# A change to a kernel

A Trainium2 kernel in Tile. Each change is traced through the code before it is run; then its result is given, and at the end why.

## The kernel

This version passes the check below.

~~~python
from collections import deque
from contextlib import ExitStack
from functools import partial
import concourse.bass as bass
import concourse.tile as tile
from concourse import mybir
from concourse.masks import make_identity
from concourse._compat import with_exitstack
F32 = mybir.dt.float32
U16 = mybir.dt.uint16
AF = mybir.ActivationFunctionType
ALU = mybir.AluOpType
AX = mybir.AxisListType
PSUM = bass.MemoryType.PSUM
DRAM = bass.MemoryType.DRAM
@with_exitstack
def tile_conv_knn_mamba(ctx: ExitStack, tc: tile.TileContext, w: dict, out: bass.AP):
    nc = tc.nc
    x = w["x"]
    NB, C, H, W = x.shape
    L = H * W
    WS = 8
    NN = WS * WS
    K = 9
    KO = K - 1
    NQ = H // WS
    NW = W // WS
    NP = NW // 2
    Q = 512
    QH = Q // 2
    QJ = Q // 128
    O = w["L0_conv_ew"].shape[1]
    NS = w["L1_conv_A_log"].shape[2]
    R = w["L1_conv_dt_w"].shape[1]
    D = w["L1_conv_dt_w"].shape[2]
    NL = w["L1_conv_ln_g"].shape[0]
    NT = w["L1_conv_conv_w"].shape[1]
    HALO = NT - 1
    CB = 64
    NB3 = D // CB
    NPR = NS // 2
    EPS = 1e-5
    assert C == 96 and O == 2 * C and D == 2 * C and WS * W == Q and D == 128 + CB and NN == CB
    const = ctx.enter_context(tc.tile_pool(name="const", bufs=1))
    dram1 = ctx.enter_context(tc.tile_pool(name="dram1", bufs=1, space=DRAM))
    dram = ctx.enter_context(tc.tile_pool(name="dram", bufs=3, space=DRAM))
    ident = const.tile([128, 128], F32, name="ident")
    make_identity(nc, ident)
    cmat = const.tile([C, C], F32, name="cmat")
    nc.vector.tensor_scalar(cmat, ident[:C, :C], -1.0 / C, None, ALU.add)
    node = const.tile([NN, 1], F32, name="node")
    nc.gpsimd.iota(node, pattern=[[0, 1]], base=0, channel_multiplier=1, allow_small_or_imprecise_dtypes=True)
    neg1 = const.tile([128, 1], F32, name="neg1")
    nc.vector.memset(neg1, -1.0)
    eps_t = const.tile([128, 1], F32, name="eps_t")
    nc.vector.memset(eps_t, EPS)
    NOH = 2
    ohs = []
    for i in range(NOH):
        oh = const.tile([128, 2, NN, KO], F32, name=f"oh{i}")
        for j in range(2):
            nc.vector.tensor_copy(
                oh[NN:128, j], ident[NN:128, NN:128].unsqueeze(2).to_broadcast([NN, NN, KO])
            )
        ohs.append(oh)
    NHS = 2
    own = const.tile([NN + 1, NN], F32, name="own")
    nc.vector.memset(own, -0.5)
    nc.vector.tensor_copy(own[:NN], ident[:NN, :NN])
    hss = []
    for i in range(NHS):
        hs = const.tile([NN + 1, NW, NN], F32, name=f"hs{i}")
        nc.vector.tensor_scalar(hs[:NN], ident[:NN, :NN].unsqueeze(1).to_broadcast([NN, NW, NN]), -1e30, None, ALU.mult)
        hss.append(hs)
    def load(name, shape, src):
        t = const.tile(shape, F32, name=name)
        nc.sync.dma_start(out=t, in_=src)
        return t
    def column(name, key, n=1):
        src = w[key].rearrange("(n p o) -> p n o", n=n, o=1)
        return load(name, [C, n, 1], src)
    def compact(name, src):
        t = const.tile([128, 2], F32, name=name)
        src = src.rearrange("(p o) -> p o", o=1)
        nc.sync.dma_start(out=t[:, 0:1], in_=src[:128])
        for h in range(2):
            nc.sync.dma_start(out=t[h * CB : (h + 1) * CB, 1:2], in_=src[128:])
        return t
    def rows(name, src, n):
        t = const.tile([128, 3, n], F32, name=name)
        nc.vector.memset(t, 0.0)
        nc.sync.dma_start(out=t[:, 0, :], in_=src[:128])
        for h in range(2):
            nc.sync.dma_start(out=t[h * CB : (h + 1) * CB, 1 + h, :], in_=src[128:])
        return t
    fc1T = load("fc1T", [C, C], w["L0_conv_fc1_w"])
    fc1_b, fc1_s, fc1_t = (column(f"fc1_{k}", f"L0_conv_fc1_{k}") for k in "bst")
    ewT = load("ewT", [C, 2, O], w["L0_conv_ew"].rearrange("(j p) o -> p j o", p=C))
    e_b, e_s, e_t = (compact(f"e{k}", w[f"L0_conv_e{k}"]) for k in "bst")
    fc2T = rows("fc2T", w["L0_conv_fc2_w"], C)
    fc2_b, fc2_s, fc2_t = (column(f"fc2_{k}", f"L0_conv_fc2_{k}") for k in "bst")
    srow = load("fc2_srow", [128, C], w["L0_conv_fc2_s"].unsqueeze(0).to_broadcast([128, C]))
    nc.vector.tensor_tensor(fc2T, fc2T, srow.unsqueeze(1).to_broadcast([128, 3, C]), ALU.mult)
    for bb, ss, tt in ((fc1_b, fc1_s, fc1_t), (e_b, e_s, e_t), (fc2_b, fc2_s, fc2_t)):
        nc.vector.tensor_tensor(bb, bb, ss, ALU.mult)
        nc.vector.tensor_tensor(bb, bb, tt, ALU.add)
    ewd = const.tile([C, O], F32, name="ewd")
    nc.vector.tensor_tensor(ewd, ewT[:, 0, :], ewT[:, 1, :], ALU.subtract)
    ew1 = ewT[:, 0, :]
    ew2 = ewT[:, 1, :]
    dup = ident.rearrange("p (h c) -> p h c", h=2)
    fold = const.tile([128, CB], F32, name="fold")
    nc.vector.tensor_tensor(fold, dup[:, 0], dup[:, 1], ALU.add)
    bsel = const.tile([R + 2 * NS + 1, NPR, 128], F32, name="bsel")
    nc.vector.tensor_copy(
        bsel.rearrange("k p (h c) -> k (p h) c", h=2),
        ident[: R + 2 * NS + 1, R : R + NS].unsqueeze(2).to_broadcast([R + 2 * NS + 1, NS, CB]),
    )
    ones_c = const.tile([C, 1], F32, name="ones_c")
    nc.vector.memset(ones_c, 1.0)
    mhalf = const.tile([128, QJ], F32, name="mhalf")
    nc.vector.memset(mhalf, -0.5)
    NHN = 2
    hns = []
    for i in range(NHN):
        t = const.tile([C + 1, HALO + Q], F32, name=f"hn{i}")
        nc.vector.memset(t, 1.0)
        hns.append(t)
    dbls = []
    for i in range(2):
        t = const.tile([R + 2 * NS + 1, Q], F32, name=f"dbl{i}")
        nc.vector.memset(t, 1.0)
        dbls.append(t)
    conv_in, z_in, conv_b, xproj, dt_w, a_neg, dp_diag, out_w = ([] for _ in range(8))
    with tc.tile_pool(name="setup", bufs=2) as sp, tc.tile_pool(name="setup_ps", bufs=2, space=PSUM) as spp:
        for i in range(NL):
            iw = sp.tile([C, 2 * D], F32, tag="iw", name=f"in_w{i}")
            nc.sync.dma_start(out=iw, in_=w["L1_conv_in_w"][i])
            g = sp.tile([C, 1], F32, tag="g", name=f"g{i}")
            nc.sync.dma_start(out=g, in_=w["L1_conv_ln_g"][i].rearrange("(p o) -> p o", o=1))
            lb = sp.tile([C, C + 1], F32, tag="lb", name=f"lb{i}")
            nc.vector.memset(lb, 0.0)
            nc.sync.dma_start(out=lb[:, C : C + 1], in_=w["L1_conv_ln_b"][i].rearrange("(p o) -> p o", o=1))
            gw = sp.tile([C, 2 * D], F32, tag="gw", name=f"gw{i}")
            nc.vector.tensor_scalar(gw, iw, g, None, ALU.mult)
            cm = sp.tile([C, C + 1], F32, tag="cm", name=f"cm{i}")
            nc.vector.memset(cm, 0.0)
            nc.vector.tensor_copy(cm[:, :C], cmat)
            pb = spp.tile([C + 1, 2 * D], F32, tag="pb", name=f"pb{i}")
            nc.tensor.matmul(pb, lhsT=cm, rhs=gw, start=True, stop=False)
            nc.tensor.matmul(pb, lhsT=lb, rhs=iw, start=False, stop=True)
            wz = const.tile([C + 1, D], F32, name=f"z_in{i}")
            nc.vector.tensor_copy(wz, pb[:, D:])
            z_in.append(wz)
            cw = sp.tile([C + 1, NT, D], F32, tag="cw", name=f"cw{i}")
            nc.sync.dma_start(
                out=cw.rearrange("p k d -> p (k d)"),
                in_=w["L1_conv_conv_w"][i].rearrange("k d -> (k d)").unsqueeze(0).to_broadcast([C + 1, NT * D]),
            )
            wc = const.tile([C + 1, NT, D], F32, name=f"conv_in{i}")
            nc.vector.tensor_tensor(wc, cw, pb[:, :D].unsqueeze(1).to_broadcast([C + 1, NT, D]), ALU.mult)
            conv_in.append(wc)
            conv_b.append(compact(f"conv_b{i}", w["L1_conv_conv_b"][i]))
            xproj.append(rows(f"xproj{i}", w["L1_conv_xproj_w"][i], R + 2 * NS))
            out_w.append(rows(f"out_w{i}", w["L1_conv_out_w"][i], C))
            dw = const.tile([R + 2 * NS + 1, D], F32, name=f"dt_w{i}")
            nc.vector.memset(dw, 0.0)
            nc.sync.dma_start(out=dw[:R], in_=w["L1_conv_dt_w"][i])
            nc.sync.dma_start(out=dw[R + 2 * NS :], in_=w["L1_conv_dt_b"][i].rearrange("(o d) -> o d", o=1))
            dt_w.append(dw)
            an = const.tile([128, NB3, NPR], F32, name=f"a{i}")
            for k in range(NB3):
                for h in range(2):
                    nc.sync.dma_start(
                        out=an[h * CB : (h + 1) * CB, k, :],
                        in_=w["L1_conv_A_log"][i].rearrange("(k c) (n h) -> h k c n", c=CB, h=2)[h, k],
                    )
            nc.scalar.activation(an, an, AF.Exp)
            nc.vector.tensor_scalar(an, an, -1.0, None, ALU.mult)
            a_neg.append(an)
            dp = compact(f"dp{i}", w["L1_conv_Dp"][i])
            dd = const.tile([128, 2, 128], F32, name=f"dp_diag{i}")
            for j in range(2):
                nc.vector.tensor_scalar(dd[:, j, :], ident, dp[:, j : j + 1], None, ALU.mult)
            dp_diag.append(dd)
    gpT = load("gpT", [C, C], w["L1_conv_gp_w"])
    gp_b = column("gp_b", "L1_conv_gp_b")
    fusT = load("fusT", [C, 2, C], w["L1_conv_fus_w"].rearrange("(j p) o -> p j o", p=C))
    fus_b = column("fus_b", "L1_conv_fus_b")
    bn_g = column("bn_g", "L1_conv_bn_g")
    bn_b = column("bn_b", "L1_conv_bn_b")
    stats = const.tile([C, NB * NQ, nc.vector.BN_STATS_DIM], F32, name="stats")
    x1_d = [dram1.tile([C, L], F32, name=f"x1_d{b}") for b in range(NB)]
    o_d = [dram1.tile([C, L], F32, name=f"o_d{b}") for b in range(NB)]
    main = ExitStack()
    pr = main.enter_context(tc.tile_pool(name="ring", bufs=2))
    pb = main.enter_context(tc.tile_pool(name="ps_b", bufs=1, space=PSUM))
    pd = main.enter_context(tc.tile_pool(name="ps_d", bufs=3, space=PSUM))
    py = main.enter_context(tc.tile_pool(name="ps_y", bufs=1, space=PSUM))
    pm = main.enter_context(tc.tile_pool(name="ps_m", bufs=2, space=PSUM))
    seqs = {}
    between = deque()
    NDA = 12
    TABLE = object()
    means = {}
    gcs = {}
    NSEQ = 13
    def half(h):
        return slice(h * CB, (h + 1) * CB)
    closing, opening = [], []
    def apart(products, use):
        closing.append((products, use))
    def close_steps():
        while closing:
            products, use = closing.pop(0)
            opening.append(partial(use, products()))
    def open_steps():
        while opening:
            opening.pop(0)()
    def by_pixel(src, name):
        ps = pm.tile([128, QJ], F32, tag="mm", name=name)
        for j in range(QJ):
            nc.tensor.matmul(
                ps[:, j : j + 1],
                lhsT=src.rearrange("c (p j) -> c j p", j=QJ)[:, j, :],
                rhs=ones_c,
                start=True,
                stop=True,
            )
        return ps
    nodes_of = {}
    chosen_of = {}
    def nearest(b, q):
        nm = f"{b}_{q}"
        xr = pr.tile([C, Q], F32, tag="seq", name=f"x_{nm}", bufs=NSEQ)
        seqs[b, q] = xr
        nc.sync.dma_start(out=xr, in_=x[b].rearrange("c h w -> c (h w)")[:, bass.ts(q, Q)])
        yield
        yield
        pf = pm.tile([C, Q], F32, tag="mm", name=f"pf_{nm}")
        nc.tensor.matmul(pf, lhsT=fc1T, rhs=xr, start=True, stop=True)
        y = pr.tile([C, Q], F32, tag="y0", name=f"y_{nm}")
        nodes_of[b, q] = y
        nc.scalar.activation(
            y.rearrange("p (w r c) -> p r w c", w=NW, r=WS),
            pf.rearrange("p (r w c) -> p r w c", r=WS, w=NW),
            AF.Identity,
            bias=fc1_b[:, 0, :],
            scale=fc1_s[:, 0, :],
        )
        yield
        sq = pr.tile([C, Q], F32, tag="sq", name=f"sq_{nm}")
        nc.gpsimd.tensor_tensor(sq, y, y, ALU.mult)
        yield
        r4 = pr.tile([128, 2, QJ], F32, tag="r4", name=f"r4_{nm}")
        def clamped(ps):
            nc.vector.tensor_scalar(r4[:, 0], ps, 1e-24, None, ALU.max)
            nc.vector.tensor_copy(r4[:, 1], ps)
        apart(partial(by_pixel, sq, f"ss_{nm}"), clamped)
        yield
        nc.gpsimd.tensor_tensor(r4[:, 0], r4[:, 0], mhalf, ALU.pow)
        nc.gpsimd.tensor_tensor(r4[:, 1], r4[:, 1], r4[:, 0], ALU.mult)
        nc.gpsimd.tensor_tensor(r4[:, 1], r4[:, 1], r4[:, 0], ALU.mult)
        yield
        r4_d = dram.tile([2, Q], F32, tag="r4_d", name=f"r4d_{nm}")
        nc.sync.dma_start(out=r4_d.rearrange("t (p j) -> p t j", j=QJ), in_=r4[:, 0:2])
        rn = pr.tile([C, Q], F32, tag="rs", name=f"rn_{nm}")
        nc.sync.dma_start(out=rn, in_=r4_d[0:1, :].to_broadcast([C, Q]))
        hs = hss[(b * NQ + q) % NHS]
        nc.sync.dma_start(out=hs[NN : NN + 1].rearrange("o w j -> o (w j)"), in_=r4_d[1:2, :])
        yield
        yield
        yield
        xn = pr.tile([C, Q], F32, tag="xn", name=f"xn_{nm}", bufs=1)
        nc.gpsimd.tensor_tensor(xn, y, rn, ALU.mult)
        yield
        sc = pm.tile([128, NP, NN], F32, tag="mm", name=f"sc_{nm}")
        hs4 = hs.rearrange("k (p h) j -> k p h j", h=2)
        for h in range(2):
            nc.tensor.matmul(sc[half(h)], lhsT=own, rhs=hs4[:, :, h, :], start=True, stop=False)
            for p in range(NP):
                nodes = xn[:, bass.ts(2 * p + h, NN)]
                nc.tensor.matmul(sc[half(h), p, :], lhsT=nodes, rhs=nodes, start=False, stop=(p == NP - 1))
        scs = pr.tile([128, NP, NN], F32, tag="scs", name=f"scs_{nm}", bufs=1)
        nc.scalar.copy(scs, sc)
        yield
        idx = pr.tile([128, NP, KO], U16, tag="idx", name=f"idx_{nm}")
        for p in range(NP):
            m1 = pr.tile([128, KO], F32, tag="m1", name=f"m1_{nm}_{p}")
            nc.vector.max(m1, scs[:, p, :])
            nc.vector.max_index(idx[:, p, :], m1, scs[:, p, :])
            if p % 2:
                yield
        idx_d = dram.tile([NP, 128, KO], U16, tag="idx_d", name=f"idxd_{nm}")
        nc.sync.dma_start(out=idx_d.rearrange("p i k -> i p k"), in_=idx)
        chosen_of[b, q] = idx_d
    def edges(b, q):
        nm = f"{b}_{q}"
        y = nodes_of.pop((b, q))
        idx_d = chosen_of.pop((b, q))
        hqa = pr.tile([128, Q], F32, tag="hqa", name=f"hqa_{nm}", bufs=1)
        hqb = pr.tile([128, QH], F32, tag="hqb", name=f"hqb_{nm}", bufs=1)
        hqa4 = hqa.rearrange("p (r w c) -> p w r c", r=WS, w=NW)
        hqb4 = hqb.rearrange("p (r w c) -> p w r c", r=WS, w=NP)
        for hf in range(2):
            idb = pr.tile([NN, NP, NN * KO], U16, tag="idb", name=f"idb_{nm}_{hf}", bufs=1)
            nc.sync.dma_start(
                out=idb.rearrange("j w n -> j (w n)"),
                in_=idx_d.rearrange("(s p) i k -> s (p i k)", s=2)[hf : hf + 1].to_broadcast([NN, NP * NN * KO]),
            )
            yield
            yield
            vus = []
            for p in range(2):
                oh = ohs[p]
                used = pr.tile([NN, 1], F32, tag="used", name=f"used_{nm}_{hf}_{p}")
                nc.vector.tensor_scalar(
                    oh[0:NN].rearrange("j w i k -> j w (i k)"),
                    idb[:, 2 * p : 2 * p + 2, :],
                    node,
                    0.0,
                    ALU.is_equal,
                    ALU.add,
                    accum_out=used,
                )
                pv = pm.tile([128, 2, O], F32, tag="mm", name=f"pv_{nm}_{hf}_{p}")
                for h in range(2):
                    nodes = y[:, bass.ts(4 * hf + 2 * p + h, NN)]
                    nc.tensor.matmul(pv[0:NN, h, :], lhsT=nodes, rhs=ew2, start=True, stop=True)
                    nc.tensor.matmul(pv[NN:128, h, :], lhsT=nodes, rhs=ewd, start=True, stop=True)
                vu = pr.tile([128, 2, O], F32, tag="vu", name=f"vu_{nm}_{hf}_{p}")
                nc.scalar.copy(vu, pv)
                vus.append(vu)
                yield
            for p in range(2):
                ohw = [ohs[p][:, h].rearrange("j i k -> j (i k)") for h in range(2)]
                for part in range(3):
                    t = pm.tile([128, Q], F32, tag="mm", name=f"t_{nm}_{hf}_{p}_{part}")
                    if part < 2:
                        nc.tensor.matmul(t, lhsT=vus[p][:, part, :128], rhs=ohw[part], start=True, stop=True)
                    else:
                        for h in range(2):
                            nc.tensor.matmul(
                                t[half(h)], lhsT=vus[p][:, h, 128:], rhs=ohw[h], start=True, stop=True
                            )
                    g = pr.tile([128, Q], F32, tag="da", name=f"g_{nm}_{hf}_{p}_{part}", bufs=NDA)
                    j = part // 2
                    nc.scalar.activation(g, t, AF.Gelu, bias=e_b[:, j : j + 1], scale=e_s[:, j : j + 1])
                    w2 = 2 * hf + p
                    between.append(
                        partial(
                            nc.vector.tensor_reduce,
                            hqb4[:, w2] if part == 2 else hqa4[:, 2 * w2 + part],
                            g.rearrange("p (r c k) -> p r c k", r=WS, k=KO),
                            AX.X,
                            ALU.max,
                        )
                    )
                if p == 0:
                    yield TABLE
            if hf == 0:
                t = pm.tile([128, Q], F32, tag="mm", name=f"ta_{nm}")
                nc.tensor.matmul(t, lhsT=ew1[:, :128], rhs=y, start=True, stop=True)
                sa = pr.tile([128, Q], F32, tag="sa", name=f"sa_{nm}", bufs=1)
                nc.scalar.activation(
                    sa.rearrange("p (r w c) -> p r w c", r=WS, w=NW),
                    t.rearrange("p (w r c) -> p r w c", r=WS, w=NW),
                    AF.Gelu,
                    bias=e_b[:, 0:1],
                    scale=e_s[:, 0:1],
                )
                t = pm.tile([128, QH], F32, tag="mm", name=f"tb_{nm}")
                y4 = y.rearrange("c (p h i) -> c h p i", h=2, i=NN)
                for h in range(2):
                    nc.tensor.matmul(t[half(h)], lhsT=ew1[:, 128:], rhs=y4[:, h], start=True, stop=True)
                sb = pr.tile([128, QH], F32, tag="sb", name=f"sb_{nm}", bufs=1)
                nc.scalar.activation(
                    sb.rearrange("p (r w c) -> p r w c", r=WS, w=NP),
                    t.rearrange("p (w r c) -> p r w c", r=WS, w=NP),
                    AF.Gelu,
                    bias=e_b[:, 1:2],
                    scale=e_s[:, 1:2],
                )
            nc.scalar.preload_act_table_set("natural_log_exp_and_others")
            yield
            if hf == 0:
                yield
                yield
        yield
        yield
        nc.vector.tensor_tensor(hqa, hqa, sa, ALU.max)
        nc.vector.tensor_tensor(hqb, hqb, sb, ALU.max)
        yield
        xr = seqs[b, q]
        def product():
            pf = pm.tile([C, Q], F32, tag="mm", name=f"pf2_{nm}")
            nc.tensor.matmul(pf, lhsT=fc2T[:, 0, :], rhs=hqa, start=True, stop=False)
            pf4 = pf.rearrange("o (r p h c) -> o h r p c", r=WS, h=2, c=WS)
            for h in range(2):
                nc.tensor.matmul(
                    pf4[:, h],
                    lhsT=fc2T[:, 1 + h, :],
                    rhs=hqb.rearrange("k (r p c) -> k r p c", r=WS, c=WS),
                    start=False,
                    stop=(h == 1),
                )
            return pf
        apart(product, lambda pf: nc.vector.scalar_tensor_tensor(xr, pf, fc2_b[:, 0, :], xr, ALU.add, ALU.add))
        yield
        nc.sync.dma_start(out=x1_d[b][:, bass.ts(q, Q)], in_=xr)
        if q == 0:
            means[b] = pr.tile([C, NQ], F32, tag="mean", name=f"mean_{b}")
        nc.vector.reduce_sum(means[b][:, q : q + 1], xr, AX.X)
        yield
    def pooled(b):
        mean = pr.tile([C, 1], F32, tag="mean1", name=f"mean1_{b}")
        nc.vector.reduce_sum(mean, means.pop(b), AX.X)
        yield
        pg = pm.tile([C, 1], F32, tag="mm", name=f"pg_{b}")
        nc.tensor.matmul(pg, lhsT=gpT, rhs=mean, start=True, stop=True)
        yield
        gp = pr.tile([C, 1], F32, tag="gp", name=f"gp_{b}")
        nc.scalar.activation(gp, pg, AF.Relu, bias=gp_b[:, 0, :], scale=1.0 / L)
        yield
        gc = pr.tile([C, 1], F32, tag="gc", name=f"gc_{b}")
        def product():
            ps = pm.tile([C, 1], F32, tag="mm", name=f"pg2_{b}")
            nc.tensor.matmul(ps, lhsT=fusT[:, 1, :], rhs=gp, start=True, stop=True)
            return ps
        apart(product, lambda ps: nc.vector.tensor_tensor(gc, ps, fus_b[:, 0, :], ALU.add))
        yield
        gcs[b] = gc
    items = [(b, i, k) for b in range(NB) for i in range(NL) for k in range(NQ)]
    NI = len(items)
    made = {}
    def norm(n):
        b, i, k = items[n]
        nm = f"{b}_{i}_{k}"
        seq = seqs[b, k]
        hn = hns[n % NHN]
        if k == 0:
            nc.gpsimd.memset(hn[:, :HALO], 0.0)
        else:
            nc.gpsimd.tensor_copy(hn[:, :HALO], hns[(n - 1) % NHN][:, Q:])
        pc = pm.tile([C, Q], F32, tag="mm", name=f"pc_{nm}")
        nc.tensor.matmul(pc, lhsT=cmat, rhs=seq, start=True, stop=True)
        sq = pr.tile([C, Q], F32, tag="sq", name=f"sqv_{nm}")
        nc.scalar.activation(sq, pc, AF.Square)
        yield
        v4 = pr.tile([128, QJ], F32, tag="v4", name=f"v4_{nm}")
        apart(
            partial(by_pixel, sq, f"pvar_{nm}"),
            lambda ps: nc.vector.tensor_scalar(v4, ps, 1.0 / C, EPS, ALU.mult, ALU.add),
        )
        yield
        nc.gpsimd.tensor_tensor(v4, v4, mhalf, ALU.pow)
        yield
        rs_d = dram.tile([128, QJ], F32, tag="rs_d", name=f"rsd_{nm}")
        nc.sync.dma_start(out=rs_d, in_=v4)
        rs = pr.tile([C, Q], F32, tag="rs", name=f"rs_{nm}")
        nc.sync.dma_start(out=rs, in_=rs_d.rearrange("p j -> (p j)").unsqueeze(0).to_broadcast([C, Q]))
        yield
        yield
        nc.gpsimd.tensor_tensor(hn[:C, HALO:], seq, rs, ALU.mult)
    def prelude(n):
        b, i, k = items[n]
        nm = f"{b}_{i}_{k}"
        hn = hns[n % NHN]
        xc = pr.tile([128, Q + QH], F32, tag="xc", name=f"xc_{nm}")
        z = pr.tile([128, Q + QH], F32, tag="z", name=f"z_{nm}", bufs=3)
        def project(wt, taps, part, out, bias):
            ps = pm.tile([128, QH if part else Q], F32, tag="mm", name=f"pj{part}_{nm}_{taps}")
            for t in range(taps):
                off = HALO + 1 - taps + t
                if part == 0:
                    nc.tensor.matmul(
                        ps, lhsT=wt[:, t, :128], rhs=hn[:, off : off + Q], start=(t == 0), stop=(t == taps - 1)
                    )
                    continue
                for h in range(2):
                    nc.tensor.matmul(
                        ps[half(h)],
                        lhsT=wt[:, t, 128:],
                        rhs=hn[:, off + h * QH : off + (h + 1) * QH],
                        start=(t == 0),
                        stop=(t == taps - 1),
                    )
            nc.scalar.activation(out[:, Q:] if part else out[:, :Q], ps, AF.Silu, bias=bias)
        project(conv_in[i], NT, 0, xc, conv_b[i][:, 0:1])
        yield TABLE
        project(conv_in[i], NT, 1, xc, conv_b[i][:, 1:2])
        for part in range(2):
            project(z_in[i].unsqueeze(1), 1, part, z, 0.0)
        nc.scalar.preload_act_table_set("natural_log_exp_and_others")
        yield
        yield
        dbl = dbls[n % 2]
        ps = pm.tile([R + 2 * NS, Q], F32, tag="mm", name=f"pd_{nm}")
        nc.tensor.matmul(ps, lhsT=xproj[i][:, 0, :], rhs=xc[:, :Q], start=True, stop=False)
        for h in range(2):
            nc.tensor.matmul(
                ps[:, bass.ts(h, QH)], lhsT=xproj[i][:, 1 + h, :], rhs=xc[:, Q:], start=False, stop=(h == 1)
            )
        nc.scalar.copy(dbl[: R + 2 * NS], ps)
        yield
        c_d = dram.tile([NS, Q], F32, tag="c_d", name=f"cd_{nm}")
        nc.sync.dma_start(out=c_d, in_=dbl[R + NS : R + 2 * NS, :])
        e = pr.tile([128, Q + QH], F32, tag="e", name=f"e_{nm}", bufs=1)
        rl = pr.tile([128, Q + QH], F32, tag="rl", name=f"rl_{nm}", bufs=1)
        va = pm.tile([128, Q], F32, tag="mm", name=f"pdta_{nm}")
        nc.tensor.matmul(va, lhsT=dt_w[i][:, :128], rhs=dbl, start=True, stop=True)
        vb = pm.tile([128, QH], F32, tag="mm", name=f"pdtb_{nm}")
        for h in range(2):
            nc.tensor.matmul(
                vb[half(h)], lhsT=dt_w[i][:, 128:], rhs=dbl[:, bass.ts(h, QH)], start=True, stop=True
            )
        for v, cols in ((va, slice(0, Q)), (vb, slice(Q, Q + QH))):
            nc.scalar.activation(e[:, cols], v, AF.Abs)
            nc.scalar.activation(rl[:, cols], v, AF.Relu)
        nc.scalar.activation(e, e, AF.Exp, scale=-1.0)
        s1 = pr.tile([128, Q + QH], F32, tag="s1", name=f"s1_{nm}", bufs=1)
        nc.scalar.activation(s1, e, AF.Identity, bias=1.0)
        ln = pr.tile([128, Q + QH], F32, tag="ln", name=f"ln_{nm}", bufs=1)
        nc.scalar.activation(ln, s1, AF.Ln)
        nc.scalar.activation(s1, s1, AF.Identity, bias=neg1)
        yield
        nc.gpsimd.tensor_tensor(e, e, s1, ALU.subtract)
        nc.gpsimd.tensor_tensor(ln, ln, e, ALU.add)
        yield
        nc.gpsimd.tensor_tensor(ln, ln, rl, ALU.add)
        nc.gpsimd.tensor_tensor(s1, ln, xc, ALU.mult)
        yield
        pairs = []
        for what, src in (("delta", ln), ("u", s1)):
            t = pr.tile([128, NB3, Q], F32, tag=what, name=f"{what}_{nm}")
            for h in range(2):
                for k in range(2):
                    nc.sync.dma_start(out=t[half(h), k, :], in_=src[half(k), :Q])
                for k in range(2):
                    nc.sync.dma_start(out=t[half(h), 2, bass.ts(k, QH)], in_=src[half(k), Q:])
            pairs.append(t)
        made[n] = (xc, z, dbl, c_d, *pairs)
    def chosen(n, p):
        b, i, k = items[n]
        nm = f"{b}_{i}_{k}_{p}"
        _, _, _, c_d, delta, _ = made[n]
        ct = pr.tile([128, Q], F32, tag="ct", name=f"ct_{nm}", bufs=4)
        for h in range(2):
            nc.sync.dma_start(out=ct[half(h)], in_=c_d[2 * p + h : 2 * p + h + 1, :].to_broadcast([CB, Q]))
        das = []
        for c in range(NB3):
            da = pr.tile([128, Q], F32, tag="da", name=f"da_{nm}_{c}", bufs=NDA)
            nc.scalar.activation(da, delta[:, c, :], AF.Exp, scale=a_neg[i][:, c, p : p + 1])
            das.append(da)
        return ct, das
    def bcast(n, p):
        bt = pb.tile([128, Q], F32, tag="bt", name=f"bt_{n}_{p}")
        nc.tensor.matmul(bt, lhsT=bsel[:, p, :], rhs=made[n][2], start=True, stop=True)
        return bt
    def times_b(n, p, c, bt):
        db = pd.tile([128, Q], F32, tag="db", name=f"db_{n}_{p}_{c}")
        nc.vector.tensor_tensor(db, made[n][5][:, c, :], bt, ALU.mult)
        return db
    def folded(n, p, hb, y):
        i = items[n][1]
        xc = made[n][0]
        if p == 0:
            nc.tensor.matmul(y[0], lhsT=dp_diag[i][:, 0, :], rhs=xc[:, :Q], start=True, stop=False)
            nc.tensor.matmul(y[1], lhsT=dp_diag[i][:, 1, :], rhs=xc[:, Q:], start=True, stop=False)
        for h in range(2):
            nc.tensor.matmul(y[0][half(h)], lhsT=fold, rhs=hb[:, h, :], start=False, stop=(p == NPR - 1))
        for h in range(2):
            nc.tensor.matmul(
                y[1][half(h)], lhsT=fold, rhs=hb[:, 2, bass.ts(h, QH)], start=False, stop=(p == NPR - 1)
            )
    def gate(n, y):
        z = made[n][1]
        nc.vector.tensor_tensor(z[:, :Q], z[:, :Q], y[0], ALU.mult)
        nc.vector.tensor_tensor(z[:, Q:], z[:, Q:], y[1], ALU.mult)
    def tail(n):
        b, i, k = items[n]
        nm = f"{b}_{i}_{k}"
        seq = seqs[b, k]
        z = made[n][1]
        def product():
            po = pm.tile([C, Q], F32, tag="mm", name=f"pow_{nm}")
            nc.tensor.matmul(po, lhsT=out_w[i][:, 0, :], rhs=z[:, :Q], start=True, stop=False)
            for h in range(2):
                nc.tensor.matmul(
                    po[:, bass.ts(h, QH)], lhsT=out_w[i][:, 1 + h, :], rhs=z[:, Q:], start=False, stop=(h == 1)
                )
            return po
        apart(product, lambda po: nc.vector.tensor_tensor(seq, seq, po, ALU.add))
        del made[n]
        if i == NL - 1:
            yield
            po = pm.tile([C, Q], F32, tag="mm", name=f"po_{nm}")
            nc.tensor.matmul(po, lhsT=fusT[:, 0, :], rhs=seq, start=True, stop=True)
            o = pr.tile([C, Q], F32, tag="o", name=f"o_{nm}", bufs=1)
            nc.scalar.activation(o, po, AF.Identity, bias=gcs[b])
            yield
            nc.vector.bn_stats(stats[:, b * NQ + k, :], o)
            nc.sync.dma_start(out=o_d[b][:, bass.ts(k, Q)], in_=o)
    def drain(*several):
        several = list(several)
        while several:
            open_steps()
            several = [g for g in several if next(g, several) is not several]
            close_steps()
            while between:
                between.popleft()()
        open_steps()
    main.enter_context(tc.manual_schedule())
    drain(nearest(0, 0))
    for q in range(NQ):
        drain(*([nearest(0, q + 1)] if q + 1 < NQ else []), edges(0, q))
    for n in range(3):
        drain(norm(n))
        if n < 2:
            drain(prelude(n))
    AHEAD = 2
    order = [(n, p) for n in range(NI) for p in range(NPR)]
    coming = deque(order)
    soon = {}
    def ahead():
        if coming:
            t = coming.popleft()
            soon[t] = chosen(*t)
    for _ in range(AHEAD):
        ahead()
    bt = bcast(*order[0])
    first = times_b(*order[0], 0, bt)
    going = []
    held = False
    state = y = behind = None
    near_row = NQ
    edge_row = NQ
    for m, (n, p) in enumerate(order):
        b, i, k = items[n]
        nm = f"{b}_{i}_{k}"
        after = order[m + 1] if m + 1 < len(order) else None
        if n % 2 == 1 and p == 5 and near_row < NB * NQ:
            going.append(nearest(*divmod(near_row, NQ)))
            near_row += 1
        if n > 1 and n % 2 == 1 and p == 6 and edge_row < NB * NQ:
            going.append(edges(*divmod(edge_row, NQ)))
            edge_row += 1
        if p == 0 and k == 0:
            state = pr.tile([128, NPR, NB3], F32, tag="state", name=f"state_{nm}")
        if p == 0 and i == 0 and k == 4:
            going.append(pooled(b))
        if p == 3 and n + 3 < NI:
            going.insert(0, norm(n + 3))
        if p == 5 and n + 2 < NI:
            going.insert(0, prelude(n + 2))
        ct, das = soon.pop((n, p))
        dbs = [first, times_b(n, p, 1, bt), times_b(n, p, 2, bt)]
        if after is not None:
            bt = bcast(*after)
        if p == 0 and behind is not None:
            folded(*behind, y)
        hb = pr.tile([128, NB3, Q], F32, tag="hb", name=f"hb_{nm}_{p}", bufs=3)
        for c in range(NB3):
            if c == 1:
                if p == 1 and n:
                    gate(n - 1, y)
                    going.append(tail(n - 1))
                open_steps()
                if not held:
                    ahead()
                held = False
                still = []
                for steps in going:
                    step = next(steps, going)
                    held = held or step is TABLE
                    if step is not going:
                        still.append(steps)
                going = still
                close_steps()
            if c == 2 and after is not None:
                first = times_b(*after, 0, bt)
            nc.vector.tensor_tensor_scan(
                hb[:, c, :], das[c], dbs[c], state[:, p, c : c + 1] if k else 0.0, ALU.mult, ALU.add
            )
            if between and p not in (0, 1):
                between.popleft()()
        if p and behind is not None:
            if p == 1:
                y = [
                    py.tile([128, Q], F32, tag="ya", name=f"ya_{nm}"),
                    py.tile([128, QH], F32, tag="yb", name=f"yb_{nm}"),
                ]
            folded(*behind, y)
        if k + 1 < NQ:
            nc.gpsimd.tensor_copy(state[:, p, :].unsqueeze(2), hb[:, :, Q - 1 : Q])
        nc.gpsimd.tensor_tensor(hb, hb, ct.unsqueeze(1).to_broadcast([128, NB3, Q]), ALU.mult)
        behind = (n, p, hb)
        while not held and len(soon) < AHEAD and coming:
            ahead()
    folded(*behind, y)
    gate(NI - 1, y)
    drain(tail(NI - 1))
    main.close()
    mv = const.tile([C, nc.vector.BN_AGGR_DIM], F32, name="mv")
    nc.vector.bn_aggr(mv, stats.rearrange("p n s -> p (n s)"))
    gain = const.tile([C, 1], F32, name="gain")
    nc.scalar.activation(gain, mv[:, 1:2], AF.Sqrt, bias=eps_t[:C])
    nc.vector.reciprocal(gain, gain)
    nc.vector.tensor_tensor(gain, gain, bn_g[:, 0, :], ALU.mult)
    shift = const.tile([C, 1], F32, name="shift")
    nc.vector.tensor_tensor(shift, mv[:, 0:1], gain, ALU.mult)
    nc.vector.tensor_tensor(shift, bn_b[:, 0, :], shift, ALU.subtract)
    F = L // 2
    with tc.tile_pool(name="bn", bufs=3) as pn:
        for b in range(NB):
            for h in range(2):
                cols = bass.ts(h, F)
                o = pn.tile([C, F], F32, tag="o", name=f"bo_{b}_{h}")
                nc.sync.dma_start(out=o, in_=o_d[b][:, cols])
                r = pn.tile([C, F], F32, tag="r", name=f"br_{b}_{h}")
                nc.sync.dma_start(out=r, in_=x1_d[b][:, cols])
                nc.scalar.activation(o, o, AF.Identity, bias=shift, scale=gain)
                nc.vector.tensor_tensor(o, o, r, ALU.add)
                nc.scalar.dma_start(out=out[b].rearrange("c h w -> c (h w)")[:, cols], in_=o)
_SWAPPED = ("L1_conv_conv_w",)
_TRANSPOSED = ("L0_conv_fc1_w", "L0_conv_ew", "L0_conv_fc2_w", "L1_conv_gp_w", "L1_conv_fus_w")
def kernel(**inputs):
    import numpy as np
    import concourse.bacc as bacc
    from concourse.bass_utils import run_bass_kernel_spmd
    nc = bacc.Bacc("TRN2", target_bir_lowering=False, num_devices=1)
    arrays, aps = {}, {}
    for name, a in inputs.items():
        a = np.asarray(a)
        a = np.swapaxes(a, 1, 2) if name in _SWAPPED else a.T if name in _TRANSPOSED else a
        a = np.ascontiguousarray(a)
        arrays[f"in_{name}"] = a
        aps[name] = nc.dram_tensor(f"in_{name}", a.shape, mybir.dt.from_np(a.dtype), kind="ExternalInput").ap()
    out = nc.dram_tensor("out", arrays["in_x"].shape, F32, kind="ExternalOutput").ap()
    with tile.TileContext(nc) as tc:
        tile_conv_knn_mamba(tc, aps, out)
    r = run_bass_kernel_spmd(nc, [arrays], core_ids=[0])
    return r.results[0]["out"]
~~~

## The check

Each version is built for the chip and then run in the instruction-level simulator with its race detector on. The run must end, and the outputs must be finite and agree with the reference within bounds. A version can fail by a data race, a semaphore race, a deadlock, NaN or inf, wrong values, a read of memory that it has not written, or a refusal by the build. The simulator fills memory that was never written with NaN and refuses most reads of bytes that still belong to an earlier tile. Tile gives a tile its slot at its first write; tiles of one tag take their slots in the order in which the code first writes them, while other ready work may be reordered; a deadlock over slots is found when the kernel is built. The race detector takes semaphore waits and drains, with what follows from them, as order. Queue order serves between TensorE's matmuls and transposes, except in the row-tile case below; on another engine it does not order a compute instruction's write after an earlier compute instruction's read, whatever the distance. It also counts as data races, when nothing orders them, two engines on one PSUM bank and 32-partition quadrant, reads included; two matmuls from different row tiles of one tiling mode into one bank and quadrant; and two Pool instructions in which different Q7 cores both read or both write the same 16 partitions, the cores being counted from each operand's start partition. A wait on an engine's compute instruction covers its earlier compute instructions. Most reads of SBUF or PSUM bytes last written under another tensor's name are refused, padding included.

## Change 1, to the kernel above

~~~diff
--- before.py
+++ after.py
@@ -200,6 +200,7 @@
     pm = main.enter_context(tc.tile_pool(name="ps_m", bufs=2, space=PSUM))
     seqs = {}
     between = deque()
+    later = []
     NDA = 12
     TABLE = object()
     means = {}
@@ -347,7 +348,7 @@
                     j = part // 2
                     nc.scalar.activation(g, t, AF.Gelu, bias=e_b[:, j : j + 1], scale=e_s[:, j : j + 1])
                     w2 = 2 * hf + p
-                    between.append(
+                    later.append(
                         partial(
                             nc.vector.tensor_reduce,
                             hqb4[:, w2] if part == 2 else hqa4[:, 2 * w2 + part],
@@ -564,14 +565,14 @@
     def folded(n, p, hb, y):
         i = items[n][1]
         xc = made[n][0]
-        if p == 0:
-            nc.tensor.matmul(y[0], lhsT=dp_diag[i][:, 0, :], rhs=xc[:, :Q], start=True, stop=False)
-            nc.tensor.matmul(y[1], lhsT=dp_diag[i][:, 1, :], rhs=xc[:, Q:], start=True, stop=False)
+        if p == 3:
+            nc.tensor.matmul(y[0], lhsT=dp_diag[i][:, 0, :], rhs=xc[:, :Q], start=False, stop=False)
+            nc.tensor.matmul(y[1], lhsT=dp_diag[i][:, 1, :], rhs=xc[:, Q:], start=False, stop=False)
         for h in range(2):
-            nc.tensor.matmul(y[0][half(h)], lhsT=fold, rhs=hb[:, h, :], start=False, stop=(p == NPR - 1))
+            nc.tensor.matmul(y[0][half(h)], lhsT=fold, rhs=hb[:, h, :], start=(p == 0), stop=(p == NPR - 1))
         for h in range(2):
             nc.tensor.matmul(
-                y[1][half(h)], lhsT=fold, rhs=hb[:, 2, bass.ts(h, QH)], start=False, stop=(p == NPR - 1)
+                y[1][half(h)], lhsT=fold, rhs=hb[:, 2, bass.ts(h, QH)], start=(p == 0), stop=(p == NPR - 1)
             )
     def gate(n, y):
         z = made[n][1]
@@ -594,6 +595,8 @@
         del made[n]
         if i == NL - 1:
             yield
+            yield
+            yield
             po = pm.tile([C, Q], F32, tag="mm", name=f"po_{nm}")
             nc.tensor.matmul(po, lhsT=fusT[:, 0, :], rhs=seq, start=True, stop=True)
             o = pr.tile([C, Q], F32, tag="o", name=f"o_{nm}", bufs=1)
@@ -607,8 +610,8 @@
             open_steps()
             several = [g for g in several if next(g, several) is not several]
             close_steps()
-            while between:
-                between.popleft()()
+            while later:
+                later.pop(0)()
         open_steps()
     main.enter_context(tc.manual_schedule())
     drain(nearest(0, 0))
@@ -645,11 +648,13 @@
         if n > 1 and n % 2 == 1 and p == 6 and edge_row < NB * NQ:
             going.append(edges(*divmod(edge_row, NQ)))
             edge_row += 1
+        between.extend(later)
+        later.clear()
         if p == 0 and k == 0:
             state = pr.tile([128, NPR, NB3], F32, tag="state", name=f"state_{nm}")
         if p == 0 and i == 0 and k == 4:
             going.append(pooled(b))
-        if p == 3 and n + 3 < NI:
+        if p == 7 and n + 3 < NI:
             going.insert(0, norm(n + 3))
         if p == 5 and n + 2 < NI:
             going.insert(0, prelude(n + 2))
@@ -664,6 +669,7 @@
             if c == 1:
                 if p == 1 and n:
                     gate(n - 1, y)
+                if p == 4 and n:
                     going.append(tail(n - 1))
                 open_steps()
                 if not held:
~~~

### Trace

1. Hunks in order.
 - A list `later` is added.
 - The gelu reductions (`hqa4`/`hqb4` from the `g` tiles, tag `da`, 12 slots) go to `later`, not `between`.
 - In `folded`, the `dp_diag` matmuls move from p == 0 to p == 3 with `start=False`, and the `fold` matmuls get `start=(p == 0)` (banks `ya`, `yb`).
 - `tail` gains two bare yields before `po`.
 - `drain` empties `later` instead of `between`.
 - Each trip of the main loop moves `later` into `between`.
 - `norm(n + 3)` enters at p == 7 instead of 3.
 - `tail(n - 1)` enters at p == 4 instead of 1; `gate` stays at p == 1.

2. Constants. `WS * W == Q` gives W = 64 and NW = 8. D = 192, CB = 64, so NB3 = 3. NS is an input dimension that is not printed. The tests p == 5, 6 and 7 need NPR of at least 8, and NS = 16 gives NPR = 8. That is assumed below. Support: `prelude(n+2)` has 8 segments starting at p = 5, so `made[n+2]` appears at (n+1, 4), and `chosen(n+2, 0)` needs it around (n+1, 6).

3. PSUM flags. Does the late diagonal still accumulate? `folded(n, 0)` runs at (n, 1) and writes `y[0][half(0)]` then `y[0][half(1)]`, both with start. Per the Trainium skill's PSUM page, a first matmul clears bits of the bank only over the quadrants it writes. Half 0 covers quadrants 0 and 1, half 1 covers 2 and 3, so the second start does not touch the first half. For `y[1]` the same holds over 256 columns. All output elements then have their bits set, so the `dp_diag` pair with `start=False` at p == 3 adds. The operands all have K = 128, hence no different row tiles. The sum is the same set of terms.

4. Is `xc` still alive at that read? `folded(n, 3)` is issued in trip (n, 4), and `xc` has two slots. `xc(n+2)` is first written by `prelude(n + 2)`, which first steps at (n, 5), after the read, so its Silu waits on an already issued matmul. `made[n]` is deleted by `tail(n)` at (n+1, 4), after `folded(n, 7)` at (n+1, 0). Closed.

5. `norm` at p == 7. Segments for item n+3: halo, `pc`, `sq` at (n,7); pvar at (n+1,0); pow at (n+1,1); DMAs at (n+1,2); nothing at (n+1,3); the `hn` multiply at (n+1,4). `prelude(n+3)` starts at (n+1,5), one trip later. The halo copy reads `hns[(n + 2) % 2]`, finished at (n,4). The buffer overwritten belongs to item n+1, whose prelude read it last at (n-1,6). Tag `rs`: norm's tile lives from p = 2 to 4, nearest's from p = 3 to 6, in two slots. It fits, with one trip of slack.

6. Reductions. `edges` starts at p = 6; its segment j falls at p = (5 + j) mod 8. Gelus are in segments 5, 6, 13, 14, at p = 2, 3, 2, 3. Those of p = 2 enter `between` at p = 3 and are popped there, three per trip; those of p = 3 are popped at p = 4. `nc.vector.tensor_tensor(hqa, hqa, sa, ALU.max)` is segment 17, at p = 6. All six reductions of each half precede it. In `drain`, `later` is emptied every round, as `between` was.

7. `da` slots. With m0 the p = 2 trip: groups of three are D(m0+2), Ga, then Gb at m0+1, D(m0+3) at its end, D(m0+4) at m0+2. When Gb is written, live tiles are two of D(m0+1), three of D(m0+2), two of Ga: 7 plus 3 is 10. When D(m0+4) is written: two of D(m0+2), two of Gb, three of D(m0+3): again 10 of 12. If slots rotate strictly instead, D(m0+4) waits for the m0+2 scans, which need nothing from it. The later pops do not close a cycle.

8. `tail` at p == 4 and its neighbours. The product is issued at (n, 4), the add to `seq` at (n, 5). `z` has three slots; `z(n+2)` reuses `z(n-1)` and is written at (n, 6), after the product. Pending `apart` products: norm at p = 0, nearest at 1, pooled at 3, tail at 4, edges at 7, never two at once in the two `mm` slots. The `seq` ring of 13, with the two layers that the nearest cadence fits: row 13 loads at (11, 5), and the last read of row 0 is `po` of tail(8) at (9, 7). That order holds.

9. How many trips does a last-layer tail need? Next 1 ends at the first yield, next 2 at the second, next 3 at the third, next 4 does `po` and `o` and yields, next 5 does `nc.vector.bn_stats(stats[:, b * NQ + k, :], o)` and the store to `o_d`. Middle case: tail(n-1) entered at (n, 4) takes p = 4, 5, 6, 7 and then (n+1, 0). It completes because another trip follows.

10. Last case: tail(NI-2) enters at (NI-1, 4). Trips p = 4, 5, 6, 7 supply four nexts. The loop then ends, with the generator still in `going`. What follows is `folded(*behind, y)`, `gate(NI - 1, y)`, `drain(tail(NI - 1))`, `main.close()`. The `drain` call receives only the new tail; no line steps `going` again. Item NI-2 has i = NL-1, so the fifth segment matters. Before the change the tail entered at p = 1 and needed three nexts, p = 1, 2, 3, so nothing was left over.

11. Consequence. Column NB * NQ - 2 of `stats` is never written, nor are 512 columns of `o_d[NB - 1]`. Does anything else write them? `stats` is only written by that `bn_stats`; no memset covers it. `o_d` is only written by that store. Yet `nc.vector.bn_aggr(mv, stats.rearrange("p n s -> p (n s)"))` reads all columns, and the final loop loads all of `o_d[b]`. Both read unwritten bytes, on every schedule. If those reads were let through, the NaN fill would spread through `mv`, `gain` and `shift` to the whole output.

12. Weighing. Flags, rings, reduction order and norm timing hold. The abandoned tail is certain for NPR = 8; a larger NPR would give it its fifth next. The forecast is a read of never-written `stats` or `o_d` memory, with NaN in the output as its other face; finite wrong values are much less likely.

Verdict before the run: it reads memory that it has not written, or goes out of bounds (chance of passing: 5 in 100).

### Result

The version read memory that it had not written, or went out of bounds.

~~~text
RuntimeError: Attempt to read data for sbuf tensor stats_278 (id: 74) accessed memory that's partially uninitialized
~~~

## Trying a fix

Steps 10 and 11 found this. The message's `stats_278` is the tile `stats`, reported partially uninitialized: column NB * NQ - 2 lacks the `bn_stats` of tail(NI-2), left suspended in `going`. The repair supplies its fifth `next` before `bn_aggr`, keeping both added yields and the entry at p == 4.

~~~diff
--- before.py
+++ after.py
@@ -706,5 +706,5 @@
     folded(*behind, y)
     gate(NI - 1, y)
-    drain(tail(NI - 1))
+    drain(*going, tail(NI - 1))
     main.close()
     mv = const.tile([C, nc.vector.BN_AGGR_DIM], F32, name="mv")
~~~

The first round of `drain` steps the old tail first, which writes the missing `stats` column and the missing part of `o_d`, then starts tail(NI-1). The single slot of `o` is reused only after the old tail's reads are written down, so no slot cycle arises. Only one `apart` product is pending. The remaining risk is a second fault in the moved norm, diagonal or reductions that this read hid; the rings and PSUM flags recount as sound. Chance of passing: 89 in 100.

The patched version passed the check.

The run passed, which confirms that the missing `next` was the whole of what the check refused; the patched version was not run on a chip. The patch cures the fault and keeps all hunks, adding no wait beyond the tail's own last segment. Dropping one of the two bare yields would also serve, since the tail would then end at p = 7, but it gives up part of the change. No run tested a hunk alone.

## Why change 1 failed

The deciding rule is in the code: a generator left in `going` issues nothing more once the main loop ends, and `drain` steps only the generators passed to it. In the passing kernel `drain(tail(NI - 1))` was safe because three nexts, at p = 1, 2 and 3, finished the earlier tail. A chip would be harmed too, by the code alone: the aggregate and the final loop would use whatever bytes lay there (not run).

The trace in hindsight. Steps 9 and 10 decided it, and step 11 carried the count to the reads of unwritten memory.

Step 2 assumed NS = 16, hence NPR = 8; the results fit that. Step 8 rested on unprinted sizes: "two layers", and NQ = 8 behind the load of row 13 at (11, 5). The pass of the patched version, which keeps the moved diagonal, `norm` timing and reduction queue, supports steps 3 to 8 in the simulator only. The unwritten `o_d` columns of step 11 are a second effect of the same lost next, cured by the same line.

To carry over. When a change adds yields to a generator or starts it later in a software pipeline, count the nexts that the last instances get before the loop ends, and check that the final drain also steps what is still pending.
